# A change to a kernel

A Trainium2 kernel in Tile. Each change is traced through the code before it is run; then its result is given, and at the end why.

## The inputs

From the reference program:

~~~python
kernel_name = 'mk_macaron_d1_jaxref_r8_12f43a'
~~~

The reference program's inputs, by name, type and shape:

~~~text
L0_attn_x: float32 [8, 1024, 128]
L0_attn_w_q: float32 [128, 128]
L0_attn_w_k: float32 [128, 128]
L0_attn_w_v: float32 [128, 128]
L0_ffn_input_ids: int32 [2, 64]
L0_ffn_gate_w: float32 [16, 128]
L0_ffn_gate_b: float32 [16]
L0_ffn_w13: float32 [16, 128, 128]
L0_ffn_w2: float32 [16, 128, 64]
L0_ffn_w13_s: float32 [128, 128]
L0_ffn_w2_s: float32 [128, 64]
~~~

## The kernel

This version passes the check below. Parts that the changes do not touch are left out, as marked.

~~~python
import math
from contextlib import ExitStack
# ... lines 3 to 11 stand in the diff
PSUM = bass.MemoryType.PSUM
P = 128
TOPK = 4
ROUTE_SCALE = 2.5
LN_EPS = 1e-5
TAKEN = 3.0e38
# ... lines 18 to 20 left out
def kernel_body(
    ctx: ExitStack,
    tc: tile.TileContext,
    x: bass.AP,
    w_qkv: bass.AP,
    gate_w: bass.AP,
    gate_b: bass.AP,
    w_gate: bass.AP,
    w_up: bass.AP,
    w_sh: bass.AP,
# ... lines 31 to 36 stand in the diff
    B, S, D = x.shape
    E = gate_w.shape[1]
    I = w_sh_down.shape[0]
    NT = S // P
    GT = 4
    NG = NT // GT
    W = GT * P
    EI = E * I
    NP = EI // P
    SCALE = 1.0 / math.sqrt(D)
# ... lines 47 to 54 stand in the diff
    dram = ctx.enter_context(tc.tile_pool(name="dram", bufs=3, space=bass.MemoryType.DRAM))
    ps_all = ctx.enter_context(tc.tile_pool(name="ps_all", bufs=1, space=PSUM))
    psum = ps_all.tile([P, 8 * W], F32, name="psum")
    def bank(i, n=1):
        return psum[:, i * W : (i + n) * W]
    held = {n: set() for n in range(8)}
    by_age = [6, 7, 1, 2, 3, 4, 5]
    now = [-1]
    def other_bank():
        for n in by_age:
            free = not held[n] & {now[0] - 1, now[0], now[0] + 1} and now[0] >= 0
            if n > 5 or free:
                by_age.remove(n)
                by_age.append(n)
                return bank(n)
    def tiles_of(ap):
        return ap.rearrange("p (j q) -> p j q", q=P)
    ident = const.tile([P, P], F32, name="ident")
    make_identity(nc, ident)
    causal = const.tile([P, P], F32, name="causal")
    make_causal_mask(nc, causal, MASKED)
# ... lines 76 to 85 stand in the diff
        if g == 0:
            xs[b] = xpool.tile([P, NT, D], F32, tag="x", name=f"x{b}")
        tiles = slice(g * GT, (g + 1) * GT)
        nc.sync.dma_start(
            out=xs[b][:, tiles, :], in_=x[b].rearrange("(t p) d -> p t d", p=P)[:, tiles, :]
        )
    load_x(0, 0)
    SW = P // GT
    gw = const.tile([P, SW], F32, name="gw")
# ... lines 95 to 98 left out
    ws = const.tile([P, 2 * I], F32, name="ws")
# ... lines 100 to 102 left out
    for n in range(2):
        cols = slice(n * EI // 2, (n + 1) * EI // 2)
# ... lines 105 to 110 left out
    wsd = const.tile([P, 2, D], F32, name="wsd")
    for n in range(2):
        rows = slice(n * I, (n + 1) * I)
        nc.vector.memset(wsd[rows, 1 - n, :], 0.0)
        nc.sync.dma_start(out=wsd[rows, n, :], in_=w_sh_down)
    wqkv = const.tile([P, 3, D], F32, name="wqkv")
    cs = const.tile([P, 2, S], F32, name="cs")
    for n in range(19):
        nc.tensor.matmul(bank(2)[:, :P], ident, ident, start=True, stop=True)
    def stats(key, b, tiles):
        if key not in mvs:
            mvs[key] = small.tile([P, NT, 2], F32, tag="mv", name=f"mv_{key}", bufs=16)
        for t in tiles:
            st = small.tile([P, 6], F32, tag="st", name=f"st_{key}_{t}")
            nc.vector.bn_stats(st, xs[b][:, t, :])
            nc.vector.bn_aggr(mvs[key][:, t, :], st)
    def deviation(key, g):
        tiles = slice(g * GT, (g + 1) * GT)
        rstd = small.tile([P, GT], F32, tag="rstd", name=f"rs_{key}_{g}")
# ... lines 130 to 137 stand in the diff
                xn[:, j, :], xs[b][:, t, :], mvs[key][:, t, 0:1], rstd[:, j : j + 1],
                ALU.subtract, ALU.mult,
            )
        return xn
    def transposed(key, g, xn, hT):
        pt = other_bank()
        for j in range(GT):
# ... lines 145 to 150 stand in the diff
            self.key = f"f{layer}_{b}"
        def norm_a(self):
            self.rstd = deviation(self.key, self.g)
        def norm_b(self):
            self.xn = normed(self.key, self.b, self.g, self.rstd)
        def turn(self):
            self.hT = ln.tile([P, W], F32, tag="hT", name=f"hT_{self.nm}")
            transposed(self.key, self.g, self.xn, self.hT)
        def route_a(self):
            lt = other_bank()[:, :P]
            for j in range(GT):
                nc.tensor.matmul(
# ... lines 163 to 169 stand in the diff
            nc.tensor.transpose(self.lg, self.lt, ident)
        def score(self):
            self.sc = small.tile([P, GT, E], F32, tag="sc", name=f"sc_{self.nm}")
            lg = self.lg.rearrange("p (j e) -> p j e", e=SW)[:, :, :E]
            nc.scalar.activation(self.sc, lg, AF.Exp, scale=-1.0)
# ... lines 175 to 181 stand in the diff
            self.m8 = small.tile([P, GT, 8], F32, tag="m8", name=f"m8_{self.nm}")
            for j in range(GT):
                nc.vector.max(self.m8[:, j, :], self.bi[:, j, :E])
            nc.vector.memset(self.m8[:, :, TOPK:], PAD)
        def top_b(self):
            self.rp = small.tile([P, GT, E + TOPK], F32, tag="rp", name=f"rp_{self.nm}")
            for j in range(GT):
                nc.vector.match_replace(
                    self.rp[:, j, :], self.m8[:, j, :], self.bi[:, j, :], TAKEN
                )
        def top_c(self):
            sel = small.tile([P, GT, E], F32, tag="sel", name=f"sel_{self.nm}")
            nc.vector.tensor_tensor(sel, self.rp[:, :, :E], self.bi[:, :, :E], ALU.not_equal)
            nc.vector.tensor_tensor(sel, sel, self.sc, ALU.mult)
            tot = small.tile([P, GT], F32, tag="tot", name=f"tot_{self.nm}")
            nc.vector.tensor_reduce(tot, sel, AX.X, ALU.add)
            nc.vector.reciprocal(tot, tot)
            self.comb = small.tile([P, E, GT], F32, tag="comb", name=f"comb_{self.nm}")
            nc.vector.scalar_tensor_tensor(
# ... lines 201 to 207 stand in the diff
            cT = small.tile([P, P], F32, tag="cT", name=f"cT_{self.nm}", bufs=2)
# ... lines 209 to 222 stand in the diff
            nc.tensor.matmul(
                bank(2 * (k % 2) + 1), wg[:, units], self.hT, start=True, stop=True
# ... lines 225 to 231 stand in the diff
            if self.n > 0 or k > 0:
                self.gate(k)
            nc.tensor.matmul(u_ps, wu[:, units], self.hT, start=True, stop=True)
            sg = work.tile([P, W], F32, tag="sg", name=f"sg_{nm}")
            nc.scalar.activation(sg, g_ps, AF.Silu)
            hid = self.hidT[:, k, :]
# ... lines 238 to 244 stand in the diff
            for j in tiles:
                nc.tensor.matmul(
                    self.y_of(j), self.hidT[:, k, j * P : (j + 1) * P], wd[:, k, :],
                    start=(k == 0 and self.n == 0 and j == tiles[0]),
                    stop=(k == NP - 1 and j == tiles[-1]),
                )
        def down_shared(self, tiles=range(GT)):
            for j in tiles:
# ... lines 253 to 256 left out
        def add(self, tiles=range(GT), queue=nc.sync):
# ... lines 258 to 260 left out
            xg = xs[self.b][:, ts, :]
            nc.vector.scalar_tensor_tensor(xg, y, 0.5, xg, ALU.mult, ALU.add)
            if self.layer == 1:
                queue.dma_start(
                    out=out[self.b].rearrange("(t p) d -> p t d", p=P)[:, ts, :], in_=xg
                )
    class Shared:
        def __init__(self, pair):
            self.pair = pair
# ... lines 270 to 284 stand in the diff
        def deviations(self):
            self.rstd = [deviation(self.key, g) for g in range(NG)]
            b = self.b
            self.q = att.tile([P, S], F32, tag="q", name=f"q_{b}")
            self.k = att.tile([P, S], F32, tag="k", name=f"k_{b}")
            self.v = att.tile([P, NT, D], F32, tag="v", name=f"v_{b}")
            self.rl = small.tile([P, NT], F32, tag="rl", name=f"rl_{b}")
            self.hT = ln.tile([P, S], F32, tag="hTa", name=f"hT_{self.key}", bufs=1)
            self.xn = [None] * NG
        def norm(self, g):
            self.xn[g] = normed(self.key, self.b, g, self.rstd[g])
        def turn(self, g):
            transposed(self.key, g, self.xn[g], self.hT[:, g * W : (g + 1) * W])
        def project(self, w, g):
# ... lines 299 to 308 stand in the diff
            nc.gpsimd.tensor_tensor(other, other, cs[:, 1, cols], ALU.mult)
            nc.gpsimd.tensor_tensor(r[:, cols], r[:, cols], other, ALU.add)
        def values(self, g):
            pv = tiles_of(other_bank())
            for j in range(GT):
                t = g * GT + j
                nc.tensor.matmul(
                    pv[:, j, :], self.hT[:, t * P : (t + 1) * P], wqkv[:, 2, :],
                    start=True, stop=True,
                )
            nc.scalar.copy(self.v[:, g * GT : (g + 1) * GT, :], pv)
    class Query:
        def __init__(self, heads, i):
            self.h, self.i, self.b = heads, i, heads.b
            self.nm = f"{heads.b}_{i}"
        def scores(self, first):
            h, i = self.h, self.i
            width = self.width = (i + 1) * P
            s = self.s = bank(first, 2)
            for c in range(0, width, W):
                e = min(c + W, width)
                nc.tensor.matmul(
                    s[:, c:e], h.q[:, i * P : width], h.k[:, c:e], start=True, stop=True
                )
            diag = s[:, i * P : width]
            nc.vector.tensor_tensor(diag, diag, causal, ALU.add)
            top = self.top = small.tile([P, 1], F32, tag="top", name=f"top_{self.nm}")
# ... lines 336 to 342 stand in the diff
            )
        def turn(self, half):
            if half == 0:
                self.prT = att.tile([P, NT, P], F32, tag="prT", name=f"prT_{self.nm}")
                rl = self.h.rl[:, self.i : self.i + 1]
                nc.vector.reciprocal(rl, rl)
            k = half * GT
            n = min(GT, self.i + 1 - k)
            if n <= 0:
                return
            tp = tiles_of(other_bank())
            for j in range(n):
                nc.tensor.transpose(
                    tp[:, j, :], self.pr[:, (k + j) * P : (k + j + 1) * P], ident
                )
            if half == 0:
                nc.scalar.copy(self.prT[:, k : k + n, :], tp[:, :n, :])
            else:
                nc.vector.tensor_copy(self.prT[:, k : k + n, :], tp[:, :n, :])
        def attend(self):
            i = self.i
            o = other_bank()[:, :D]
            for j in range(i + 1):
                nc.tensor.matmul(
                    o, self.prT[:, j, :], self.h.v[:, j, :], start=(j == 0), stop=(j == i)
                )
            xt = xs[self.b][:, i, :]
            nc.vector.scalar_tensor_tensor(
# ... lines 371 to 392 stand in the diff
    hold((1,), (NPER - 1, "D0"), (NPER - 1, "D8"))
    for p in range(NPER):
        hold((0,), (p, "U1"), (p, "D8"))
# ... lines 396 to 455 stand in the diff
        if gr.layer == 1:
            for t in range(gr.g * GT, (gr.g + 1) * GT):
                assert done[gr.b, t] < when(p - 2, "U5")
        if p % 2 == 0:
            pair = Shared(groups[p : p + 2])
# ... lines 461 to 481 stand in the diff
    at(0, "D6", lambda: stats("f0_1", 1, range(GT, NT)))
    def load_attention():
        nc.sync.dma_start(out=wqkv, in_=w_qkv)
        nc.sync.dma_start(out=cs, in_=rope)
    def run(p, slot):
        now[0] = when(p, slot)
        for f in jobs.pop((p, slot), []):
            f()
    gr = groups[0]
    stats("f0_0", 0, range(GT))
    gr.norm_a()
    gr.norm_b()
    gr.turn()
    gr.route_a()
    gr.gate(0)
    gr.route_b()
    gr.score()
    gr.top_a()
# ... lines 500 to 506 stand in the diff
    for p, gr in enumerate(groups):
        run(p, "U0")
        for k in range(NP):
            gr.up(k)
            if p == 0 and k < 2:
                run(p, f"U{k + 1}")
                if k == 1:
                    gr.weigh(k)
# ... lines 515 to 533 left out
        for slot in slots:
# ... lines 535 to 548 left out
):
# ... lines 550 to 553 left out
    B, S, D = x.shape
    E, I2, _ = L0_ffn_w13.shape
    I = I2 // 2
    def transposed(w):
        return np.ascontiguousarray(np.asarray(w).T)
    def halves(w):
        w = np.asarray(w)
        return np.concatenate([w[0::2], w[1::2]], axis=0)
    w_qkv = np.stack(
        [transposed(halves(L0_attn_w_q)), transposed(halves(L0_attn_w_k)), transposed(L0_attn_w_v)],
# ... lines 564 to 569 stand in the diff
    cos, sin = np.cos(angle), np.sin(angle)
    rope = np.stack(
        [np.concatenate([cos, cos], axis=0), np.concatenate([sin, -sin], axis=0)], axis=1
    )
    arrays = {
        "x": x,
        "w_qkv": w_qkv,
        "gate_w": transposed(L0_ffn_gate_w),
        "gate_b": np.asarray(L0_ffn_gate_b).reshape(1, E),
        "w_gate": transposed(w13[:, :I].reshape(E * I, D)),
        "w_up": transposed(w13[:, I:].reshape(E * I, D)),
        "w_sh": transposed(L0_ffn_w13_s),
# ... lines 582 to 587 stand in the diff
    args = [
        nc.dram_tensor(name, a.shape, mybir.dt.from_np(a.dtype), kind="ExternalInput").ap()
        for name, a in arrays.items()
    ]
    args.append(nc.dram_tensor("out_x", x.shape, F32, kind="ExternalOutput").ap())
    with tile.TileContext(nc) as tc:
        kernel_body(tc, *args)
    r = run_bass_kernel_spmd(nc, [arrays], core_ids=[0])
    return r.results[0]["out_x"]
~~~

## The check

Each version is built for the chip and then run in the instruction-level simulator with its race detector on. The run must end, and the outputs must be finite and agree with the reference within bounds. A version can fail by a data race, a semaphore race, a deadlock, NaN or inf, wrong values, a read of memory that it has not written, or a refusal by the build. The simulator fills memory that was never written with NaN and refuses most reads of bytes that still belong to an earlier tile. Tile gives a tile its slot at its first write; tiles of one tag take their slots in the order in which the code first writes them, while other ready work may be reordered; a deadlock over slots is found when the kernel is built. The race detector takes semaphore waits and drains, with what follows from them, as order. Queue order serves between TensorE's matmuls and transposes, except in the row-tile case below; on another engine it does not order a compute instruction's write after an earlier compute instruction's read, whatever the distance. It also counts as data races, when nothing orders them, two engines on one PSUM bank and 32-partition quadrant, reads included; two matmuls from different row tiles of one tiling mode into one bank and quadrant; and two Pool instructions in which different Q7 cores both read or both write the same 16 partitions, the cores being counted from each operand's start partition. A wait on an engine's compute instruction covers its earlier compute instructions. Most reads of SBUF or PSUM bytes last written under another tensor's name are refused, padding included.

## Change 1, to the kernel above

~~~diff
--- before.py
+++ after.py
@@ -3,9 +3,11 @@
 import concourse.bass as bass
 import concourse.tile as tile
 from concourse import mybir
-from concourse.masks import make_causal_mask, make_identity
+from concourse.ap import dram_disjoint_views
+from concourse.masks import make_causal_mask, make_identity, make_upper_triangular
 from concourse._compat import with_exitstack
 F32 = mybir.dt.float32
+I32 = mybir.dt.int32
 AF = mybir.ActivationFunctionType
 ALU = mybir.AluOpType
 AX = mybir.AxisListType
@@ -31,6 +33,7 @@
     w_down: bass.AP,
     w_sh_down: bass.AP,
     rope: bass.AP,
+    w_table: bass.AP,
     out: bass.AP,
 ):
     nc = tc.nc
@@ -47,8 +50,10 @@
     assert D == P and 2 * I == P and NG == 2 and B == 8
     const = ctx.enter_context(tc.tile_pool(name="const", bufs=1))
     xpool = ctx.enter_context(tc.tile_pool(name="xpool", bufs=5))
+    sort = ctx.enter_context(tc.tile_pool(name="sort", bufs=2))
+    store = ctx.enter_context(tc.tile_pool(name="store", bufs=1, space=bass.MemoryType.DRAM))
     ln = ctx.enter_context(tc.tile_pool(name="ln", bufs=2))
-    small = ctx.enter_context(tc.tile_pool(name="small", bufs=3))
+    small = ctx.enter_context(tc.tile_pool(name="small", bufs=2))
     work = ctx.enter_context(tc.tile_pool(name="work", bufs=3))
     big = ctx.enter_context(tc.tile_pool(name="big", bufs=2))
     att = ctx.enter_context(tc.tile_pool(name="att", bufs=2))
@@ -76,10 +81,34 @@
     neg_half = const.tile([P, GT], F32, name="neg_half")
     nc.gpsimd.memset(neg_half, -0.5)
     biased = []
-    for n in range(2):
+    for n in range(4):
         bi = const.tile([P, GT, E + TOPK], F32, name=f"biased{n}")
         nc.gpsimd.memset(bi[:, :, E:], PAD)
         biased.append(bi)
+    tri = const.tile([P, P], F32, name="tri")
+    make_upper_triangular(nc, tri, 1.0, diag=False)
+    ones = const.tile([P, P], F32, name="ones")
+    nc.gpsimd.memset(ones, 1.0)
+    CB = 2
+    CT = CB * NT
+    NS = CT * TOPK + E
+    counts_i = const.tile([P, CT], I32, name="counts_i")
+    nc.gpsimd.iota(counts_i, pattern=[[P, CT]], base=0, channel_multiplier=0)
+    number_i = const.tile([P, 1], I32, name="number_i")
+    nc.gpsimd.iota(number_i, pattern=[[0, 1]], base=0, channel_multiplier=1)
+    counts = const.tile([P, CT], F32, name="counts")
+    nc.gpsimd.tensor_copy(counts, counts_i)
+    number = const.tile([P, 1], F32, name="number")
+    nc.gpsimd.tensor_copy(number, number_i)
+    LEAD = 8
+    sums = []
+    for n in range(2):
+        sm = const.tile([P, LEAD + CT, E], F32, name=f"sums{n}")
+        nc.gpsimd.memset(sm[:, :LEAD, :], 0.0)
+        es = const.tile([P, LEAD + E], F32, name=f"esums{n}")
+        nc.gpsimd.memset(es[:, :LEAD], 0.0)
+        sums.append((sm, es))
+    zeros = sums[0][0][:, :LEAD, :].rearrange("p t e -> p (t e)")
     ctx.enter_context(tc.manual_schedule())
     xs, mvs = [None] * B, {}
     def load_x(b, g):
@@ -130,8 +159,8 @@
         nc.vector.tensor_scalar(rstd, mvs[key][:, tiles, 1], LN_EPS, None, ALU.add)
         nc.gpsimd.tensor_tensor(rstd, rstd, neg_half, ALU.pow)
         return rstd
-    def normed(key, b, g, rstd):
-        xn = ln.tile([P, GT, D], F32, tag=f"xn{key[0]}", name=f"xn_{key}_{g}")
+    def normed(key, b, g, rstd, tag="xn", bufs=3):
+        xn = ln.tile([P, GT, D], F32, tag=tag, name=f"xn_{key}_{g}", bufs=bufs)
         for j in range(GT):
             t = g * GT + j
             nc.vector.tensor_scalar(
@@ -145,6 +174,7 @@
             nc.tensor.transpose(tiles_of(pt)[:, j, :], xn[:, j, :], ident)
         nc.scalar.copy(hT, pt)
     class Group:
+        chunk = None
         def __init__(self, layer, b, g, n):
             self.layer, self.b, self.g, self.n = layer, b, g, n
             self.nm = f"{layer}_{b}_{g}"
@@ -163,7 +193,7 @@
                     lt[j * SW : (j + 1) * SW, :], gw, self.hT[:, j * P : (j + 1) * P],
                     start=True, stop=True, tile_position=(0, j * SW),
                 )
-            self.lt = small.tile([P, P], F32, tag="lt", name=f"lt_{self.nm}", bufs=2)
+            self.lt = small.tile([P, P], F32, tag="lt", name=f"lt_{self.nm}", bufs=1)
             nc.scalar.copy(self.lt, lt)
         def route_b(self):
             self.lg = other_bank()[:, :P]
@@ -175,7 +205,7 @@
         def top_a(self):
             nc.vector.tensor_scalar(self.sc, self.sc, 1.0, None, ALU.add)
             nc.vector.reciprocal(self.sc, self.sc)
-            self.bi = biased[self.n % 2]
+            self.bi = biased[self.n % 2 + (2 if self.chunk else 0)]
             nc.vector.tensor_tensor(
                 self.bi[:, :, :E], self.sc, gb.unsqueeze(1).broadcast_to([P, GT, E]), ALU.add
             )
@@ -201,7 +231,7 @@
                 self.comb.rearrange("p e t -> p t e"), sel, ROUTE_SCALE,
                 tot.unsqueeze(2).broadcast_to([P, GT, E]), ALU.mult, ALU.mult,
             )
-        def spread(self, parts=2):
+        def spread(self):
             n = E * GT
             ct = other_bank()[:, :P]
             nc.tensor.transpose(ct[:n, :], self.comb.rearrange("p e t -> p (e t)"), ident)
@@ -209,14 +239,19 @@
             nc.scalar.copy(cT[:n, :], ct[:n, :])
             cd = dram.tile([E, W], F32, tag="cd", name=f"cd_{self.nm}")
             nc.sync.dma_start(out=cd.rearrange("e (t p) -> (e t) p", p=P), in_=cT[:n, :])
-            pairs = cd.rearrange("(n h) s -> h n s", h=2)
-            self.cb = big.tile([P, NP, W], F32, tag="cb", name=f"cb_{self.nm}")
+            self.pairs = cd.rearrange("(n h) s -> h n s", h=2)
+            self.cb = [None] * 2
+        def load_weights(self, half, parts=1):
+            N = NP // 2
+            cb = big.tile([P, N, W], F32, tag="cb", name=f"cb_{self.nm}_{half}")
+            self.cb[half] = cb
             for q in range(parts):
-                ns = slice(q * NP // parts, (q + 1) * NP // parts)
+                ns = slice(q * N // parts, (q + 1) * N // parts)
+                src = slice(half * N + ns.start, half * N + ns.stop)
                 for h in range(2):
                     nc.sync.dma_start(
-                        out=self.cb[h * I : (h + 1) * I, ns, :],
-                        in_=pairs[h, ns, :].unsqueeze(0).broadcast_to([I, NP // parts, W]),
+                        out=cb[h * I : (h + 1) * I, ns, :],
+                        in_=self.pairs[h, src, :].unsqueeze(0).broadcast_to([I, N // parts, W]),
                     )
         def gate(self, k):
             units = slice(k * P, (k + 1) * P)
@@ -225,7 +260,7 @@
             )
         def up(self, k):
             if k == 0:
-                self.hidT = big.tile([P, NP, W], F32, tag="hidT", name=f"hidT_{self.nm}")
+                self.hidT = big.tile([P, NP, W], F32, tag="hidT", name=f"hidT_{self.nm}", bufs=1)
             nm = f"{self.nm}_{k}"
             units = slice(k * P, (k + 1) * P)
             g_ps, u_ps = bank(2 * (k % 2) + 1), bank(2 * (k % 2))
@@ -238,7 +273,9 @@
             nc.vector.tensor_tensor(hid, u_ps, sg, ALU.mult)
         def weigh(self, k):
             hid = self.hidT[:, k, :]
-            nc.gpsimd.tensor_tensor(hid, hid, self.cb[:, k, :], ALU.mult)
+            cb = self.cb[2 * k // NP][:, k % (NP // 2), :]
+            engine = nc.vector if self.n >= NPER - 4 and k % 2 else nc.gpsimd
+            engine.tensor_tensor(hid, hid, cb, ALU.mult)
         def y_of(self, j):
             return bank(0 if self.n < NPER - 1 or j < GT // 2 else 1)[:, j * P : (j + 1) * P]
         def down(self, k, tiles=range(GT)):
@@ -270,15 +307,242 @@
         def up(self):
             self.h = work.tile([P, W], F32, tag="sh", name=f"sh_{self.pair[0].nm}", bufs=1)
             for n, gr in enumerate(self.pair):
-                nc.tensor.matmul(bank(5 - n), ws, gr.hT, start=True, stop=True)
-            for n, gr in enumerate(self.pair):
-                s_ps = bank(5 - n)
+                s_ps = other_bank()
+                nc.tensor.matmul(s_ps, ws, gr.hT, start=True, stop=True)
                 ss = work.tile([P, W], F32, tag="sg", name=f"ss_{gr.nm}")
                 nc.scalar.activation(ss[I:, :], s_ps[:I, :], AF.Silu)
                 nc.vector.tensor_tensor(
                     self.h[n * I : (n + 1) * I, :], s_ps[I:, :], ss[I:, :], ALU.mult
                 )
                 gr.sh = self.h
+    class SortedGroup(Group):
+        def __init__(self, layer, b, g, n, chunk):
+            super().__init__(layer, b, g, n)
+            self.chunk = chunk
+            self.tiles = slice(n * GT, (n + 1) * GT)
+        def norm_b(self):
+            self.xn = normed(self.key, self.b, self.g, self.rstd, "xnc", CB * NG + 2)
+        def turn(self):
+            self.hT = ln.tile([P, W], F32, tag="hTs", name=f"hT_{self.nm}", bufs=3)
+            transposed(self.key, self.g, self.xn, self.hT)
+        def top_c(self):
+            chosen = self.chunk.chosen[:, self.tiles, :]
+            nc.vector.tensor_tensor(chosen, self.rp[:, :, :E], self.bi[:, :, :E], ALU.not_equal)
+            sel = small.tile([P, GT, E], F32, tag="sel", name=f"sel_{self.nm}")
+            nc.vector.tensor_tensor(sel, chosen, self.sc, ALU.mult)
+            tot = small.tile([P, GT], F32, tag="tot", name=f"tot_{self.nm}")
+            nc.vector.tensor_reduce(tot, sel, AX.X, ALU.add)
+            nc.vector.reciprocal(tot, tot)
+            nc.vector.scalar_tensor_tensor(
+                self.chunk.comb[:, self.tiles, :], sel, 0.5 * ROUTE_SCALE,
+                tot.unsqueeze(2).broadcast_to([P, GT, E]), ALU.mult, ALU.mult,
+            )
+        def shared_up(self):
+            p = other_bank()
+            nc.tensor.matmul(p, ws, self.hT, start=True, stop=True)
+            ss = work.tile([P, W], F32, tag="sg", name=f"ss_{self.nm}")
+            nc.scalar.activation(ss[I:, :], p[:I, :], AF.Silu)
+            self.h = work.tile([P, W], F32, tag="hs", name=f"sh_{self.nm}", bufs=2)
+            nc.vector.tensor_tensor(self.h[:I, :], p[I:, :], ss[I:, :], ALU.mult)
+        def shared(self):
+            y = other_bank()
+            for j in range(GT):
+                cols = slice(j * P, (j + 1) * P)
+                nc.tensor.matmul(
+                    y[:, cols], self.h[:I, cols], wsd[:I, 0, :], start=True, stop=True
+                )
+            tiles = slice(self.g * GT, (self.g + 1) * GT)
+            xg = xs[self.b][:, tiles, :]
+            nc.vector.scalar_tensor_tensor(xg, tiles_of(y), 0.5, xg, ALU.mult, ALU.add)
+            self.kept = dram.tile([P, GT, D], F32, tag="kept", name=f"kept_{self.nm}", bufs=8)
+            nc.sync.dma_start(out=self.kept, in_=xg)
+        def fetch(self):
+            self.x = sort.tile([P, GT, D], F32, tag="xr", name=f"xr_{self.nm}", bufs=1)
+            nc.sync.dma_start(out=self.x, in_=self.kept)
+        def gather(self, j, k):
+            if k == 0:
+                self.got = sort.tile([P, TOPK, D], F32, tag="got", name=f"got_{self.nm}_{j}")
+            t = self.n * GT + j
+            nc.gpsimd.indirect_dma_start(
+                out=self.got[:, k, :], out_offset=None, in_=self.chunk.results,
+                in_offset=bass.IndirectOffsetOnAxis(ap=self.chunk.place[:, t, k : k + 1], axis=0),
+            )
+        def gathered(self, j):
+            t = self.n * GT + j
+            xt = self.x[:, j, :]
+            for k in range(TOPK):
+                nc.vector.scalar_tensor_tensor(
+                    xt, self.got[:, k, :], self.chunk.weight[:, t, k : k + 1], xt,
+                    ALU.mult, ALU.add,
+                )
+            if j == GT - 1:
+                tiles = slice(self.g * GT, (self.g + 1) * GT)
+                nc.sync.dma_start(
+                    out=out[self.b].rearrange("(t p) d -> p t d", p=P)[:, tiles, :], in_=self.x
+                )
+    class Chunk:
+        def __init__(self, n, layer, batches):
+            self.n = n
+            self.groups = [
+                SortedGroup(layer, b, g, NG * m + g, self)
+                for m, b in enumerate(batches) for g in range(NG)
+            ]
+            self.rows = store.tile([NS * P, D], F32, name=f"rows{n}")
+            self.views = dram_disjoint_views(self.rows, CT * TOPK)
+            self.results = store.tile([NS * P, D], F32, name=f"results{n}")
+        def clear(self, part, parts):
+            n = NS * P // parts
+            nc.sync.dma_start(
+                out=self.rows[part * n : (part + 1) * n, :].rearrange("(p a) d -> p a d", p=P),
+                in_=zeros.unsqueeze(1).broadcast_to([P, n // P, D]),
+            )
+        def begin(self):
+            n = self.n
+            self.chosen = sort.tile([P, CT, E], F32, tag="chosen", name=f"chosen{n}", bufs=1)
+            self.comb = sort.tile([P, CT, E], F32, tag="combc", name=f"combc{n}", bufs=1)
+        def sums_of(self, k, steps, first):
+            for m, d in enumerate(steps):
+                a, b = sums[m % 2][k], sums[(m + 1) % 2][k]
+                n = a.shape[1] - LEAD
+                nc.vector.tensor_tensor(
+                    b[:, LEAD:], a[:, LEAD:], a[:, LEAD - d : LEAD - d + n], ALU.add
+                )
+            return sums[len(steps) % 2][k]
+        def count(self):
+            flat = self.chosen.rearrange("p t e -> p (t e)")
+            pk = other_bank()
+            n = CT * E
+            nc.tensor.matmul(pk[:, :n], ones, flat, start=True, stop=True)
+            nc.tensor.matmul(pk[:, n : 2 * n], tri, flat, start=True, stop=True)
+            nc.vector.tensor_copy(
+                sums[0][0][:, LEAD:, :], pk[:, :n].rearrange("p (t e) -> p t e", e=E)
+            )
+            at = self.at = sort.tile([P, CT, E], F32, tag="at", name=f"at{self.n}", bufs=1)
+            run_ = self.sums_of(0, (1, 2, 4, 8), None)
+            nc.vector.tensor_tensor(
+                at, pk[:, n : 2 * n].rearrange("p (t e) -> p t e", e=E),
+                run_[:, LEAD - 1 : LEAD - 1 + CT, :], ALU.add,
+            )
+            tot = run_[:, LEAD + CT - 1, :]
+            above = work.tile([P, E, CT], F32, tag="sg", name=f"above{self.n}")
+            nc.vector.tensor_tensor(
+                above, tot.unsqueeze(2).broadcast_to([P, E, CT]),
+                counts.unsqueeze(1).broadcast_to([P, E, CT]), ALU.is_gt,
+            )
+            nc.vector.tensor_reduce(sums[0][1][:, LEAD:], above, AX.X, ALU.add)
+            ends = self.ends = self.sums_of(1, (1, 2, 4, 8), None)
+            base = small.tile([P, E], F32, tag="base", name=f"base{self.n}", bufs=1)
+            nc.vector.tensor_scalar(
+                base, ends[:, LEAD - 1 : LEAD - 1 + E], float(P), 1.0, ALU.mult, ALU.add
+            )
+            upto = small.tile([P, E], F32, tag="upto", name=f"upto{self.n}", bufs=1)
+            nc.vector.tensor_scalar(upto, ends[:, LEAD:], number, None, ALU.is_le)
+            owner = small.tile([P, 1], F32, tag="owner", name=f"owner{self.n}", bufs=1)
+            nc.vector.tensor_reduce(owner, upto, AX.X, ALU.add)
+            self.owners = small.tile([P, SW], F32, tag="owners", name=f"ows{self.n}", bufs=1)
+            nc.vector.tensor_scalar(
+                self.owners, owner.broadcast_to([P, SW]), E - 1.0, None, ALU.min
+            )
+            nc.vector.tensor_tensor(
+                at, at, base.unsqueeze(1).broadcast_to([P, CT, E]), ALU.add
+            )
+            nc.vector.tensor_tensor(at, at, self.chosen, ALU.mult)
+        def places(self):
+            self.top = sort.tile([P, CT, 8], F32, tag="top8", name=f"top8_{self.n}")
+            for t in range(CT):
+                nc.vector.max(self.top[:, t, :], self.at[:, t, :])
+            self.place = sort.tile([P, CT, TOPK], I32, tag="place", name=f"place{self.n}")
+            nc.vector.tensor_scalar(
+                self.place, self.top[:, :, :TOPK], -1.0, None, ALU.add
+            )
+            op = other_bank()[:SW, :P]
+            nc.tensor.matmul(op, self.owners, ident, start=True, stop=True)
+            self.owner = sort.tile([1, P], I32, tag="owner", name=f"owner_i{self.n}")
+            nc.vector.tensor_scalar(self.owner, op[:1, :], float(D), None, ALU.mult)
+        def weights(self, m):
+            if m == 0:
+                self.weight = sort.tile([P, CT, TOPK], F32, tag="wk", name=f"wk{self.n}")
+            tiles = slice(m * GT, (m + 1) * GT)
+            eq = work.tile([P, GT, TOPK, E], F32, tag="sg", name=f"eq{self.n}_{m}")
+            shape = [P, GT, TOPK, E]
+            nc.vector.tensor_tensor(
+                eq, self.at[:, tiles, :].unsqueeze(2).broadcast_to(shape),
+                self.top[:, tiles, :TOPK].unsqueeze(3).broadcast_to(shape), ALU.is_equal,
+            )
+            nc.vector.tensor_tensor(
+                eq, eq, self.comb[:, tiles, :].unsqueeze(2).broadcast_to(shape), ALU.mult
+            )
+            nc.vector.tensor_reduce(self.weight[:, tiles, :], eq, AX.X, ALU.add)
+        def scatter(self, t, k):
+            nc.gpsimd.indirect_dma_start(
+                out=self.views[t * TOPK + k],
+                out_offset=bass.IndirectOffsetOnAxis(ap=self.place[:, t, k : k + 1], axis=0),
+                in_=self.groups[t // GT].xn[:, t % GT, :], in_offset=None,
+            )
+    class Rows:
+        def __init__(self, chunk, i):
+            self.chunk, self.i, self.nm = chunk, i, f"{chunk.n}_{i}"
+        def load(self):
+            self.x, self.w = [], []
+            for h in range(2):
+                q = 2 * self.i + h
+                x = sort.tile([P, GT, D], F32, tag="xs", name=f"xs{self.nm}_{h}")
+                nc.sync.dma_start(
+                    out=x,
+                    in_=self.chunk.rows[q * W : (q + 1) * W, :].rearrange("(t p) d -> p t d", p=P),
+                )
+                w = sort.tile([P, GT, 2 * D], F32, tag="wt", name=f"wt{self.nm}_{h}", bufs=4)
+                _, rows = nc.values_load_multi_w_load_instructions(
+                    self.chunk.owner[0:1, q * GT : (q + 1) * GT], engines=[mybir.EngineType.SP],
+                    min_val=0, max_val=(E - 1) * D,
+                    skip_runtime_bounds_check_because="the owner is held below the number of experts",
+                )
+                for j, row in enumerate(rows):
+                    nc.sync.dma_start(out=w[:, j, :], in_=w_table[bass.ds(row, D), :])
+                self.x.append(x)
+                self.w.append(w)
+        def turn(self):
+            self.hT = []
+            for h in range(2):
+                hT = ln.tile([P, W], F32, tag="hTs", name=f"hTs{self.nm}_{h}", bufs=3)
+                pt = other_bank()
+                for j in range(GT):
+                    nc.tensor.transpose(tiles_of(pt)[:, j, :], self.x[h][:, j, :], ident)
+                (nc.scalar.copy, nc.vector.tensor_copy)[h](hT, pt)
+                self.hT.append(hT)
+        def up(self):
+            self.h = work.tile([P, W], F32, tag="hs", name=f"hs{self.nm}", bufs=2)
+            for h in range(2):
+                p = other_bank()
+                for j in range(GT):
+                    cols = slice(j * P, (j + 1) * P)
+                    nc.tensor.matmul(
+                        p[:, cols], self.w[h][:, j, :D], self.hT[h][:, cols], start=True, stop=True
+                    )
+                ss = work.tile([P, W], F32, tag="sg", name=f"sq{self.nm}_{h}")
+                nc.scalar.activation(ss[I:, :], p[:I, :], AF.Silu)
+                nc.vector.tensor_tensor(
+                    self.h[h * I : (h + 1) * I, :], p[I:, :], ss[I:, :], ALU.mult
+                )
+        def down(self):
+            ps = [other_bank(), other_bank()]
+            for j in range(GT):
+                for h in range(2):
+                    rows, cols = slice(h * I, (h + 1) * I), slice(j * P, (j + 1) * P)
+                    nc.tensor.matmul(
+                        ps[h][:, cols], self.h[rows, cols], self.w[h][rows, j, D:],
+                        start=True, stop=True, tile_position=(h * I, 0),
+                    )
+            for h in range(2):
+                q = 2 * self.i + h
+                y = sort.tile([P, GT, D], F32, tag="ysb", name=f"ysb{self.nm}_{h}", bufs=2)
+                (nc.scalar.copy, nc.vector.tensor_copy)[h](y, tiles_of(ps[h]))
+                nc.sync.dma_start(
+                    out=self.chunk.results[q * W : (q + 1) * W, :].rearrange(
+                        "(t p) d -> p t d", p=P
+                    ),
+                    in_=y,
+                )
     class Heads:
         def __init__(self, b):
             self.b, self.key = b, f"a{b}"
@@ -299,10 +563,10 @@
             nm = f"{'qk'[w]}_{self.b}_{g}"
             r = (self.q, self.k)[w]
             cols = slice(g * W, (g + 1) * W)
-            p = bank(5 - w)
+            p = other_bank()
             nc.tensor.matmul(p, wqkv[:, w, :], self.hT[:, cols], start=True, stop=True)
             H = D // 2
-            other = work.tile([P, W], F32, tag="ot", name=f"o_{nm}", bufs=2)
+            other = work.tile([P, W], F32, tag="sg", name=f"o_{nm}")
             nc.scalar.copy(other[:H, :], p[H:, :])
             nc.scalar.copy(other[H:, :], p[:H, :])
             nc.vector.tensor_tensor(r[:, cols], p, cs[:, 0, cols], ALU.mult)
@@ -336,7 +600,7 @@
             nc.vector.tensor_reduce(top, s[:, :width], AX.X, ALU.max)
             nc.vector.tensor_scalar(top, top, -SCALE, None, ALU.mult)
         def exp(self):
-            self.pr = att.tile([P, S], F32, tag="pr", name=f"pr_{self.nm}", bufs=3)
+            self.pr = att.tile([P, S], F32, tag="pr", name=f"pr_{self.nm}")
             nc.scalar.activation(
                 self.pr[:, : self.width], self.s[:, : self.width], AF.Exp, bias=self.top,
                 scale=SCALE, accum_out=self.h.rl[:, self.i : self.i + 1],
@@ -371,22 +635,24 @@
                 xt, o, self.h.rl[:, i : i + 1], xt, ALU.mult, ALU.add
             )
             stats(f"f1_{self.b}", self.b, [i])
-    LAG = 4
-    order = [(0, b) for b in range(LAG)]
-    for b in range(LAG, B):
-        order += [(1, b - LAG), (0, b)]
-    order += [(1, b) for b in range(B - LAG, B)]
+    SCATTER = (58, 50)
+    GATHER = ((18 * 16 + 11, 50), (18 * 19, 62))
+    SORTED = 2 * CB
+    order = [(0, b) for b in range(B)] + [(1, b) for b in range(SORTED, B)]
     NPER = NG * len(order)
     groups = [
         Group(layer, b, g, 2 * n + g) for n, (layer, b) in enumerate(order) for g in range(NG)
     ]
     heads = [Heads(b) for b in range(B)]
+    chunks = [Chunk(n, 1, range(n * CB, (n + 1) * CB)) for n in range(SORTED // CB)]
     jobs = {}
     def at(p, slot, *fs):
         jobs.setdefault((p, slot), []).extend(fs)
     slots = [f"U{k}" for k in range(NP + 1)] + [f"D{k}" for k in range(NP + 1)]
     def when(p, slot):
         return p * len(slots) + slots.index(slot)
+    def place_of(n):
+        return n // len(slots), slots[n % len(slots)]
     def hold(banks, first, last):
         for n in banks:
             held[n] |= set(range(when(*first), when(*last) + 1))
@@ -396,60 +662,49 @@
         hold((1,), (p, "U1"), (p, "U8"))
         hold((2, 3), (p, "U1"), (p, "D1"))
     turn_of = {(gr.layer, gr.b, gr.g): p for p, gr in enumerate(groups)}
-    queue = [(b, i) for b in range(B) for i in range(NT)]
     starts, done = {}, {}
-    for p in range(3, 29):
-        for n in range(2 if p in (15, 21) or (p % 2 == 0 and p != 26) else 3):
-            if not queue:
-                continue
-            b, i = queue.pop(0)
-            starts.setdefault(b, p)
-            q = Query(heads[b], i)
-            s, first, e, t0, t1, a = (
-                ((p, "U7"), 4, (p, "D0"), (p, "D3"), (p, "D5"), (p, "D7")),
-                ((p, "D2"), 2, (p, "D5"), (p, "D8"), (p + 1, "U0"), (p + 1, "U2")),
-                ((p, "D4"), 4, (p, "D7"), (p + 1, "U3"), (p + 1, "U4"), (p + 1, "U5")),
-            )[n]
-            at(*s, lambda q=q, first=first: q.scores(first))
-            hold((first, first + 1), s, e)
-            at(*e, q.exp)
-            at(*t0, lambda q=q: q.turn(0))
-            at(*t1, lambda q=q: q.turn(1))
-            at(*a, q.attend)
-            done[b, i] = when(*a)
-    assert not queue
+    for n in range(B * NT):
+        b, i, p = n // NT, n % NT, 3 + n // 4
+        starts.setdefault(b, p)
+        q = Query(heads[b], i)
+        s, first, e, t0, t1, a = (
+            ((p, "U2"), 4, (p, "U4"), (p, "U6"), (p, "U7"), (p, "D0")),
+            ((p, "U6"), 4, (p, "U8"), (p, "D2"), (p, "D3"), (p, "D5")),
+            ((p, "D2"), 2, (p, "D4"), (p, "D7"), (p, "D8"), (p + 1, "U1")),
+            ((p, "D5"), 4, (p, "D7"), (p + 1, "U2"), (p + 1, "U3"), (p + 1, "U5")),
+        )[n % 4]
+        at(*s, lambda q=q, first=first: q.scores(first))
+        hold((first, first + 1), s, e)
+        at(*e, q.exp)
+        at(*t0, lambda q=q: q.turn(0))
+        at(*t1, lambda q=q: q.turn(1))
+        at(*a, q.attend)
+        done[b, i] = when(*a)
     for b in range(B):
         h, st = heads[b], starts[b]
-        ready = when(turn_of[0, b, 1] + 1, "U7")
-        if b == 0:
-            p0, p1 = st - 1, st - 1
-            places = ("U8", "D0", "D2", "D3", "D5", "D6", "D7", "D8")
-        else:
-            p0, p1 = st - 2, st - 1
-            places = ("D0", "D3", "D5", "D8", "U1", "U4", "U5", "U6")
-        assert ready < when(p0, places[0])
-        at(p0, places[0], h.deviations)
-        at(p0, places[1], lambda h=h: h.norm(0))
-        at(p0, places[2], lambda h=h: h.norm(1))
-        at(p0, places[3], lambda h=h: h.turn(0))
-        at(p1, places[4], lambda h=h: h.turn(1))
+        p = st - 1
+        assert when(turn_of[0, b, 1] + 1, "U7") < when(p, "U8")
+        at(p, "U8", h.deviations)
+        at(p, "D0", lambda h=h: h.norm(0))
+        at(p, "D2", lambda h=h: h.norm(1))
+        at(p, "D3", lambda h=h: h.turn(0))
+        at(p, "D5", lambda h=h: h.turn(1))
         for w in range(2):
-            for p, slot, g in ((p1, places[5 + w], 0), (st, ("U4", "U5")[w], 1)):
-                at(p, slot, lambda h=h, w=w, g=g: h.project(w, g))
-                hold((5 - w,), (p, slot), (p, slot))
-        at(p1, places[7], lambda h=h: h.values(0))
+            at(p, ("D6", "D7")[w], lambda h=h, w=w: h.project(w, 0))
+            at(st, ("U4", "U5")[w], lambda h=h, w=w: h.project(w, 1))
+        at(p, "D8", lambda h=h: h.values(0))
         at(st, "U6", lambda h=h: h.values(1))
     for p, gr in enumerate(groups):
         steps = (
             gr.norm_a, gr.norm_b, gr.turn, gr.route_a, gr.route_b, gr.score, gr.top_a, gr.top_b,
-            gr.top_c, gr.spread,
+            gr.top_c, gr.spread, lambda gr=gr: gr.load_weights(0), lambda gr=gr: gr.load_weights(1),
         )
         if p == 1:
             steps = steps[1:]
-            places = [(0, s) for s in ("U3", "U5", "U6", "U8", "D0", "D1", "D2", "D3", "D6")]
+            places = [(0, s) for s in ("U3", "U5", "U6", "U8", "D0", "D1", "D2", "D3", "D4", "D5", "D6")]
         else:
             places = [(p - 2, s) for s in ("U5", "D1", "D4", "D5", "D7", "D7", "D8", "D8")]
-            places += [(p - 1, "U1"), (p - 1, "U3")]
+            places += [(p - 1, "U1"), (p - 1, "U3"), (p - 1, "U6"), (p - 1, "D3")]
         if p > 0:
             for f, place in zip(steps, places):
                 at(*place, f)
@@ -461,21 +716,67 @@
             if p == 0:
                 at(0, "D0", pair.up)
                 at(0, "D3", gr.down_shared)
-                hold((4, 5), (0, "D0"), (0, "D1"))
             else:
                 jobs[p, "U0"] = [pair.up] + jobs.get((p, "U0"), [])
-                hold((4, 5), (p, "U0"), (p, "U1"))
         if gr.layer == 0:
             t = gr.g * GT
             for s in ("U5", "U7"):
                 at(p + 1, s, lambda b=gr.b, t=t: stats(f"a{b}", b, (t, t + 1)))
                 t += 2
+    PER = len(slots)
+    for c, chunk in enumerate(chunks):
+        first = 5 + 4 * c
+        at(first, "U6", chunk.begin)
+        for m, gr in enumerate(chunk.groups):
+            p = first + m
+            for t in range(gr.g * GT, (gr.g + 1) * GT):
+                assert done[gr.b, t] < when(p, "U6"), (gr.b, t)
+            steps = (
+                gr.norm_a, gr.norm_b, gr.turn, gr.route_a, gr.shared_up, gr.route_b, gr.score,
+                gr.shared, gr.top_a, gr.top_b, gr.top_c,
+            )
+            places = ("U6", "U7", "D0", "D1", "D2", "D3", "D3", "D4", "D4", "D5", "D6")
+            for f, s in zip(steps, places):
+                at(p, s, f)
+        p = first + 3
+        at(p, "D7", chunk.count)
+        at(p, "D8", chunk.places)
+        for m in range(CB * NG):
+            at(p + 1, f"U{m + 3}", lambda chunk=chunk, m=m: chunk.weights(m))
+        for n in range(10):
+            at(first - 4 + n // 3, f"D{n % 3 + 2}", lambda chunk=chunk, n=n: chunk.clear(n, 10))
+        n0 = when(p + 1, "U0")
+        for n in range(CT * TOPK):
+            at(*place_of(n0 + n * SCATTER[c] // 64), lambda chunk=chunk, n=n: chunk.scatter(n // TOPK, n % TOPK))
+        n1 = n0 + SCATTER[c] + 3
+        for i in range(NS // 8):
+            r = Rows(chunk, i)
+            m = n1 + 3 + 3 * i
+            at(*place_of(m - 3), r.load)
+            at(*place_of(m), r.turn)
+            at(*place_of(m + 1), r.up)
+            at(*place_of(m + 3), r.down)
+        n2 = max(n1 + 3 + 3 * (NS // 8) + 2, GATHER[c][0])
+        for m, gr in enumerate(chunk.groups):
+            for j in range(GT):
+                for k in range(TOPK):
+                    n = (m * GT + j) * TOPK + k
+                    if j == k == 0:
+                        at(*place_of(n2 + n * GATHER[c][1] // 64), gr.fetch)
+                    at(
+                        *place_of(n2 + n * GATHER[c][1] // 64),
+                        lambda gr=gr, j=j, k=k: gr.gather(j, k),
+                    )
+                at(
+                    *place_of(n2 + (n + 3) * GATHER[c][1] // 64 + 1),
+                    lambda gr=gr, j=j: gr.gathered(j),
+                )
     for b in range(2, B):
         p = turn_of[0, b, 0]
         for g in range(NG):
-            at(p - 4, "D8", lambda b=b, g=g: load_x(b, g))
+            at(p - 3, "D2", lambda b=b, g=g: load_x(b, g))
             at(
-                p + g - 3, "D6",
+                p + g - 3, "D8" if g == 0 else "D6",
                 lambda b=b, g=g: stats(f"f0_{b}", b, range(g * GT, (g + 1) * GT)),
             )
     at(0, "U4", lambda: stats("f0_1", 1, range(GT)))
@@ -500,7 +801,7 @@
     gr.top_b()
     gr.top_c()
     jobs[0, "U2"] = [
-        lambda: gr0.spread(4), lambda: stats("f0_0", 0, range(GT, NT)), groups[1].norm_a,
+        lambda: gr0.spread(), lambda: gr0.load_weights(0, 2), lambda: gr0.load_weights(1, 2), lambda: stats("f0_0", 0, range(GT, NT)), groups[1].norm_a,
         lambda: load_x(1, 1), load_attention, lambda: gr0.weigh(0),
     ] + jobs.get((0, "U2"), [])
     gr0 = gr
@@ -564,6 +865,7 @@
         axis=1,
     )
     w13 = np.asarray(L0_ffn_w13)
+    w2t = np.asarray(L0_ffn_w2).transpose(0, 2, 1)
     i = np.arange(D // 2, dtype=np.float32)
     theta = np.power(np.float32(10000.0), np.float32(-2.0) * (i - np.float32(1.0)) / np.float32(D))
     angle = np.arange(S, dtype=np.float32)[None, :] * theta[:, None]
@@ -582,6 +884,9 @@
         "w_down": np.asarray(L0_ffn_w2).transpose(0, 2, 1).reshape(E * I, D),
         "w_sh_down": transposed(L0_ffn_w2_s),
         "rope": rope,
+        "w_table": np.concatenate(
+            [w13.transpose(0, 2, 1)] + [np.concatenate([w2t, w2t], axis=1)], axis=2
+        ).reshape(E * D, 2 * D),
     }
     arrays = {f"in_{name}": np.ascontiguousarray(a) for name, a in arrays.items()}
     nc = bacc.Bacc("TRN2", target_bir_lowering=False, num_devices=1)
~~~

### Trace

1. Hunks in order.
- Imports, `I32`, argument `w_table`.
- Pools: `sort` (bufs 2), `store` (DRAM); `small` 3→2.
- `biased` 2→4; new `tri`, `ones`, `counts`, `number`, `sums`, `zeros`; `CT`, `NS`, `LEAD`.
- `normed`: one tag `xn`, bufs 3, or `xnc`; `lt` bufs 1.
- `spread` split from `load_weights`: `cb` in halves; `hidT` bufs 1; `weigh` partly on VectorE.
- `Shared.up`, `project`: `other_bank()` instead of banks 4/5; `other` joins tag `sg`.
- New `SortedGroup`, `Chunk`, `Rows`: tags `xnc`, `hTs`, `hs`, `kept`, `xr`, `got`, `xs`, `wt`, `ysb`; indirect DMAs on `rows`, `results`.
- `pr` bufs 3→2; new order, query, head and chunk schedules; `load_x` moved; host `w_table`.

2. Constants. `zeros` is `LEAD*E` wide and broadcast to `D`=128, so E=16. I=64 gives NP=8 and 18 slots per period. NG=2 gives NT=8, CT=16, NS=64+16=80, NPER=24.

3. SBUF per partition, in KiB.
- xpool 5×4=20.
- const: ident, causal, tri, ones 2; ws 0.5; wg, wu, wd 12 by their use; wsd 1; wqkv 1.5; cs 8; biased 1.25; sums about 3.2; about 30.
- sort: xr 2, got 4, chosen/combc/at 3, top8 1, place 0.5, owner 1, wk 0.5, xs 4, wt 16, ysb 4; 36.
- ln: xn 6, xnc 12, hTs 6, hTa 4, hT 2×2 = 4 or more; 32.
- work: sg 6, sh 2, hs 4; 12.
- big: cb 2×8, hidT 16; 32.
- att: q, k, v, prT, pr 8 each; 40.
- small: about 5.5.
The sum is about 208, at the usable ≈208 KiB that the Trainium skill, "SBUF — State Buffer", gives. The `wg`/`wu`/`wd` lines and padding are left out, so a byte total cannot be formed. The printed lines show no overflow.

4. Prefix sums. `sums_of` with four steps alternates 0→1→0→1→0, reading `a[:, LEAD-d : ...]` with d≤8. The lead is memset, and the body is written by `tensor_copy` before the first read. `run_[:, 7:23]` is the exclusive sum. `above` counts thresholds 0,128,…,1920 below `tot`, which is ceil(tot/128). An expert holds at most 2048 tokens, so 16 thresholds suffice, and Σceil ≤ 64+16 = 80 = NS. `base = ends_excl*128+1`; `place = top-1` lies in [0, 10239]. Positions are ≥1 where chosen and 0 elsewhere, so `max` yields the four chosen ones, and they are unique across the chunk.

5. Owner. Partition p counts experts with `ends ≤ p`, clamped to 15. The matmul with `ident` puts owner[n] in row 0, column n, and ×128 gives the `w_table` row. `Rows` reads columns up to q=19, 76..79, all written. `w[:, j, :D]` is `w13[e].T`, gate first, matching `p[:I]`. `w[rows, j, D:]` is `w2t` doubled. `Rows.down` sends each row tile to its own `ps[h]`: two successive `other_bank()` calls differ, as the first is moved to the end of `by_age` and 6 and 7 are always eligible.

6. Are `rows` written before they are read? `clear` covers 10×1024 = 10240 rows, periods 1–4 for chunk 0, under the name `rows0`. The scatters write through `self.views`, which declares them disjoint from one another. `Rows.load` reads `self.chunk.rows` after the last scatter in code: n0=162, last scatter at 162+57=219, first load at 223. The Trainium skill does not say how `dram_disjoint_views` is tracked. This access stays a risk, and no printed line makes it fail. `results` is fully written (last `down` at 256) before the gathers at 299.

7. x lifetimes. x_b is first written at (2b−3, D2) and takes the slot of x_{b−5}.
- x5 at (7,D2): x0's last use is `shared` at (6,D4).
- x6 at (9,D2): x1 ends at (8,D4).
- x7 at (11,D2): x2 ends at (10,D4).
`stats` for g=0 at (2b−3,D8) follows the load. Asserts: chunk group b,g runs at 5+2b+g, U6, and its last query attends at (5+2b+g−1+…). For b=0, g=0, n=3 attends (4,U5) < (5,U6); g=1, n=7 attends (5,U5) < (6,U6). Layer 1, b=4, p=16: done (12,U5) < (14,U5). Heads: (2b+2,U7) < (2b+2,U8). All hold.

8. Query order against `project`. For head b, queries 0–3 (U2, U6, D2, D5 of `st`) use columns below 512, projected at st−1. Query 4 at st+1 follows `project(w,1)` at (st,U4/U5). `q`, `k`, `v` have two slots, and the last reader of head b's slot is two heads back. `pr` with 2 slots: exps at U4, U8, D4, D7; last turns at U7, D3, D8, next U3. The exp at D4 follows the turn at U7; the exp at D7 follows D3; the next U4 follows D8 and U3. `prT`: written U6, D2, D7, U2; attended D0, D5, U1, U5; each third write follows its release.

9. Slot cycles.
- `cb`: for group p from 2 on, half 0 is written at (p−1,U6), needing group p−1's half 0 released by `weigh(0..3)`; half 1 at (p−1,D3) needs `weigh(4..7)`. The main loop's `weigh` placement is left out.
- `xnc`, 6 slots: chunk 1's third write is at (11,U7)=205. It needs chunk 0's first tile, scattered by 162+13. The fourth, at 223, needs scatters ending at 190.
- `hTs`: chunk 1's `turn` at 225 is last read at 227 (`shared_up`). `Rows.turn` at 226 takes two slots. At 229 the slots come from the 225 tile and the first 226 tile, both read by 227.
- `hs`, 2 slots: `shared_up` at 227 is queued first, then `up` at 227. `shared` at 229 releases the first, so `up` at 230 gets a slot.
- `xs`: load(i+1) is queued after turn(i) in the same slot. `wt`: load(i+2) comes after down(i) in the same slot.
- `got`, `xr`: chunk 0's last `gathered` is at 299+51+1=351−… =299+66·50//64+1=351, while chunk 1's start is max(…,342).

10. That overlap needs exact numbers. For chunk 1, n0=13·18=234, n1=287, n1+35=322, so n2=342. At slot 342, jobs run in insertion order, chunk 0 first. Chunk 0's group 3 does `fetch` at n=48: 299+37=336. Its `gathered(3)`, which stores `self.x` and releases `xr`, is at 351. Chunk 1's first `fetch` at 342 writes `xr` (bufs=1) on `nc.sync`, ahead of the `out` store at 351 on that same queue. That store is the last reader of the only slot. Under `manual_schedule` the fetch waits for a release that stands behind it on the queue.

11. Check on `got` (2 slots). Chunk 0's tile j=1 is written at n=52 → 339 and released at 299+58·50//64+1=345; j=2 is written at n=56 → 342. Chunk 1's first `got` is also written at 342, making three live tiles, and waits for 345. Its release `gathered(0)` at 342+5+1=348 needs `xr`, which is not free until 351. Chunk 0's j=3 tile (n=60 → 345) follows it in tag order and takes j=2's slot, released at 299+48+1=348. Readers: chunk 0's `gathered(2)` at 348 precedes chunk 1's in that slot. Chunk 1's `gathered(0)` on VectorE at 348 precedes chunk 0's `gathered(3)` at 351 and waits on the fetch, which waits on that `gathered(3)` and its store. In program order this is a cycle on both the sync and vector queues.

12. Weighing. The end of chunk 0's gathers, 336–351, overlaps chunk 1's start at 342 on the single `xr` slot. The fetch stands before the release on the sync queue, so the cycle follows whenever code order is kept, as `manual_schedule` and the hand-placed slots indicate. Reordering of ready work could dissolve it. The tight SBUF total would be met earlier but is not shown to overflow, and the view tracking of step 6 is only possible. The forecast is a slot deadlock found at build.

Verdict before the run: it deadlocks (chance of passing: 27 in 100).

### Result

The version deadlocked.

~~~text
DeadlockException: Deadlock detected!
Tile rs_a0_1_749 (needed by I-750, InstTensorScalarPtr from kernel.py::159) is waiting for a slot of tag 'rstd' of pool 'small' (bufs=2); all of that tag's slots are held by rs_a0_0_746, rs_f0_2_0_716.
If the tiles on a line above must be live at the same time, raise bufs= for their tag or give some of them another tag.
  line 898, in kernel: with tile.TileContext(nc) as tc:
~~~

## Trying a fix

The change cuts `small` from 3 buffers to 2, but three `rstd` tiles must live together. In period 2, `norm_a` of the group at p=4 writes `rs_f0_2_0` at U5 and `norm_b` reads it at D1. Between them, at U8, `deviations` writes `rs_a0_0` and needs a slot for `rs_a0_1`; their readers stand at D0 and D2. VectorE's writer blocks every release behind it. The repair needs a third slot for this tag alone. The same slip stands at `xr`, as step 10 says, and also inside one chunk: group 1's `fetch` is at 311, group 0's `gathered(3)` at 314. Fetching behind that store, and starting chunk 1's gathers at 351, mends it without more SBUF; the span 54 ends them at 407.

~~~diff
--- before.py
+++ after.py
@@ -156,5 +156,5 @@
     def deviation(key, g):
         tiles = slice(g * GT, (g + 1) * GT)
-        rstd = small.tile([P, GT], F32, tag="rstd", name=f"rs_{key}_{g}")
+        rstd = small.tile([P, GT], F32, tag="rstd", name=f"rs_{key}_{g}", bufs=3)
         nc.vector.tensor_scalar(rstd, mvs[key][:, tiles, 1], LN_EPS, None, ALU.add)
         nc.gpsimd.tensor_tensor(rstd, rstd, neg_half, ALU.pow)
@@ -637,5 +637,5 @@
             stats(f"f1_{self.b}", self.b, [i])
     SCATTER = (58, 50)
-    GATHER = ((18 * 16 + 11, 50), (18 * 19, 62))
+    GATHER = ((18 * 16 + 11, 50), (18 * 19 + 9, 54))
     SORTED = 2 * CB
     order = [(0, b) for b in range(B)] + [(1, b) for b in range(SORTED, B)]
@@ -763,5 +763,5 @@
                     n = (m * GT + j) * TOPK + k
                     if j == k == 0:
-                        at(*place_of(n2 + n * GATHER[c][1] // 64), gr.fetch)
+                        at(*place_of(n2 + (n + 2) * GATHER[c][1] // 64 + 1), gr.fetch)
                     at(
                         *place_of(n2 + n * GATHER[c][1] // 64),
~~~

At most three `rstd` tiles are live: a group's from U5 to D1 and two of a head from U8; a sorted group's ends at U7. Each `fetch` now follows the previous store, and at 351 chunk 0's jobs come first, so `xr` and `got` are free. The third slot costs only a few bytes, yet SBUF is nearly full. Left-out `weigh` places and the order of the row views could still hide a second fault. Chance of passing: 66 in 100.

The patched version read memory that it had not written, or went out of bounds.

~~~text
RuntimeError: Attempt to read data for sbuf tensor got_1_0_0_1_7027 (id: 1206) accessed memory that's uninitialized
~~~

### A second try, on top of the first

The build now ends, so the `rstd` cycle is gone, and a fault that it hid shows. The message names `got_1_0_0_1`: layer 1, batch 0, group 0, j=1. `gather` stores its tile in the one attribute `self.got` and replaces it at each k=0. The gathers n=0 to 3 of j=0 start at 299; n=4, which is j=1 and k=0, stands at 299+4·50//64=302, while `gathered(0)` stands at 299+6·50//64+1=304. By then `self.got` is the tile of j=1, whose last gather, n=7, is at 304 but later in insertion order. So `gathered(0)` reads columns not yet written, and the right tile is never read. The repair must keep one reference per j. Delaying gathers would lose the lead that the two slots of `got` give.

~~~diff
--- before.py
+++ after.py
@@ -321,4 +321,5 @@
             self.chunk = chunk
             self.tiles = slice(n * GT, (n + 1) * GT)
+            self.got = [None] * GT
         def norm_b(self):
             self.xn = normed(self.key, self.b, self.g, self.rstd, "xnc", CB * NG + 2)
@@ -362,8 +363,8 @@
         def gather(self, j, k):
             if k == 0:
-                self.got = sort.tile([P, TOPK, D], F32, tag="got", name=f"got_{self.nm}_{j}")
+                self.got[j] = sort.tile([P, TOPK, D], F32, tag="got", name=f"got_{self.nm}_{j}")
             t = self.n * GT + j
             nc.gpsimd.indirect_dma_start(
-                out=self.got[:, k, :], out_offset=None, in_=self.chunk.results,
+                out=self.got[j][:, k, :], out_offset=None, in_=self.chunk.results,
                 in_offset=bass.IndirectOffsetOnAxis(ap=self.chunk.place[:, t, k : k + 1], axis=0),
             )
@@ -373,5 +374,5 @@
             for k in range(TOPK):
                 nc.vector.scalar_tensor_tensor(
-                    xt, self.got[:, k, :], self.chunk.weight[:, t, k : k + 1], xt,
+                    xt, self.got[j][:, k, :], self.chunk.weight[:, t, k : k + 1], xt,
                     ALU.mult, ALU.add,
                 )
~~~

Each `gathered(j)` now reads the tile that its own four gathers filled. Two slots suffice: the tile of j+2 is first written no earlier than the slot of `gathered(j)`, and behind it in insertion order; chunk 1 begins at 351, behind chunk 0's last `gathered`. No space is added. Values in the sorted path are judged only now, as the first run never reached the end, so some risk stays. Chance of passing: 80 in 100.

The patched version passed the check.

The run confirms three `rstd` slots and one `got` reference per j; the patched version was not run on a chip. The patch cures both faults; it gives up the overlap of the two chunks' gather spans and moves each `fetch` later. No run tested the `xr` moves alone, so that cycle is not proven. "the span 54 ends them at 407": the last gather is at 404; 407 is the last `gathered`.

## Why change 1 failed

A tile gets its slot at its first write, so under `tc.manual_schedule()` a tag needs enough slots that no first write waits for a release that stands behind it on its own queue or depends on it. The deadlock message and the code give this rule. The original kernel also ran head 0's `deviations` at (2,U8), and the pool's three slots protected it. The second rule is Python's: an attribute is looked up when the lambda runs, so a job reads the latest binding.

On a chip. The build stops while the instructions are being ordered, so no program exists and nothing reaches a chip.

The trace in hindsight. The forecast was right, by a wrong cause. Steps 10–12 decided it on the `xr` cycle at 342. Step 1 listed `small` 3→2, but no step counted `rstd`, which stops the build at slot 44. Step 10 also missed that `xr` meets the same order inside chunk 0, at 311 and 314. Step 12's span 336–351 runs to chunk 0's last `gathered`; its last gather is at 348.

Step 11 is false in its `got` releases, because `self.got` is rebound before `gathered` runs. "released at …=345": j=1's tile is read by `gathered(0)` at 342. "released at 299+48+1=348": j=2's tile is read by `gathered(1)` at 345. So chunk 1's first `got` does not make three live tiles or wait for 345, and `gathered(0)` at 348 is not its release: it reads the tile bound at 342+3=345. Seeing the rebinding would have shown the second fault. Step 9 is false on the `hs` order: chunk 0's jobs are inserted first, so `up` precedes `shared_up` at 227. Both tiles are still released at 229.

The deadlock settles step 12's doubt for VectorE: code order held there. The patched version keeps the views of step 6, the `cb` placement of step 9 and the sizes of step 3 with one more `rstd` slot, and it passes, so none of these three risks fails the check.

To carry over. When a change lowers a pool's default `bufs` under a manual schedule, list every tag that inherits the default and count its live tiles from first write to last reader, including helpers that allocate several at once. Where they outnumber the slots, see whether the release stands behind the waiting write or depends on it. Where jobs run later, check also which tile each attribute names by then.
